# A change to a kernel

A Trainium2 kernel in raw Bass. Each change is traced through the code before it is run; then its result is given, and at the end why.

## The inputs

From the reference program:

~~~python
kernel_name = 'mk_rec_standalone_d1_rec_r8_ae1014'
_drawn_inputs = setup_inputs
def setup_inputs(seed: int=0):
    np.random.seed(seed)
    _w = jnp.asarray
    def _rec_inputs():
        import jax
        import jax.numpy as jnp
        _rk = jax.random.key(seed)
        r_x0 = -0.000520686 + 1.00062 * jax.random.normal(jax.random.fold_in(_rk, 1), (2048, 32, 32), jnp.float32)
        return r_x0
    r_x0 = _rec_inputs()
    def _L0_rec_setup():
        import jax, jax.numpy as jnp
        import numpy as np
        B, M, D = (256, 32, 32)
        H1, H2 = (128, 64)
        def _cin_layer(x0, x, kernel):
            m = x0.shape[1]
            h_prev = x.shape[1]
            W = kernel.reshape(m, h_prev, kernel.shape[1])
            return jnp.einsum('bmd,bhd,mho->bod', x0, x, W)
        key = jax.random.key(seed)
        ks = jax.random.split(key, 5)
        x0 = jax.random.normal(ks[0], (B, M, D), dtype=jnp.float32)
        k1 = jax.random.normal(ks[1], (M * M, M), dtype=jnp.float32) * 0.05
        k2 = jax.random.normal(ks[2], (M * M, H1), dtype=jnp.float32) * 0.05
        k3 = jax.random.normal(ks[3], (M * H1, H2), dtype=jnp.float32) * 0.05
        kf = jax.random.normal(ks[4], (M + H1 + H2, 1), dtype=jnp.float32) * 0.05
        return {'x0': x0, 'k1': k1, 'k2': k2, 'k3': k3, 'kf': kf}
    _L0_rec_all = _L0_rec_setup()
    _L0_rec_in = {k: v for k, v in _L0_rec_all.items() if k in ('k1', 'k2', 'k3', 'kf')}
    del _L0_rec_all
    return {'r_x0': r_x0, 'L0_rec_k1': _L0_rec_in['k1'], 'L0_rec_k2': _L0_rec_in['k2'], 'L0_rec_k3': _L0_rec_in['k3'], 'L0_rec_kf': _L0_rec_in['kf']}
def setup_inputs(seed=0):
    import zlib
    import numpy as np
    out = dict(_drawn_inputs(seed))
    spreads = {}
    factors = {}
    for name, (base, spread) in spreads.items():
        noise = np.random.default_rng([zlib.crc32(name.encode()), seed]).standard_normal(out[name].shape)
        drawn = base * np.exp(spread * noise) if base else spread * noise
        out[name] = jnp.asarray(drawn.astype(out[name].dtype))
    for name, factor in factors.items():
        out[name] = (out[name] * factor).astype(out[name].dtype)
    return out
~~~

## The kernel

This version passes the check below.

~~~python
from contextlib import ExitStack
import numpy as np
import concourse.bass as bass
from concourse import mybir
F32 = mybir.dt.float32
BF16 = mybir.dt.bfloat16
ALU = mybir.AluOpType
ACT = mybir.ActivationFunctionType
AX = mybir.AxisListType
B, M, D = 2048, 32, 32
H1, H2 = 128, 64
G = M
Q = 4
P = Q * M
CHUNK = 512
CHUNKS = 4
SLAB = CHUNKS * CHUNK
SLABS = B * D // SLAB
PAIR = SLAB // 2
BCH = CHUNK // D
WRAP = 2 * M
NBUF = 4
PARTS = 3
K3_PARTS = 4
ZERO, A, B_, C = (0, 0), (9, 2), (6, 6), (7, 8)
UV, UW, VW, WW = range(4)
TILES = 4
FIRST = {UV: (ZERO, A), UW: (ZERO, B_), VW: (A, C), WW: (B_, C)}
SECOND = {UW: (ZERO, C), VW: (A, B_)}
HALFWAY = slice((Q - 1) * M, P)
def index(pair, q, i):
    return tuple((i + first + step * q) % M for first, step in pair)
def rows_of_tables():
    orders = [[index(FIRST[t], q, i) for q in range(Q) for i in range(M)] for t in range(TILES)]
    rows = [[a * M + c for a, c in o] for o in orders] + [[c * M + a for a, c in o] for o in orders]
    return np.array(rows + [[(p % M) * (M + 1) for p in range(P)]])
def selections():
    pick = np.zeros((M, Q, M), np.float32)
    fold = np.zeros((Q, M, M), np.float32)
    home, fix = {}, np.zeros((P, 2, 2, P), np.float32)
    for q in range(Q):
        for i in range(M):
            for m in index((B_, C), q, i):
                pick[m, q, i] += 1
                fold[q, i, m] += 1
            for n, t in enumerate((UV, WW)):
                home[frozenset(index(FIRST[t], q, i))] = (n, q * M + i)
    for source, t in enumerate((UW, VW)):
        for q in range(Q):
            for i in range(M):
                n, row = home[frozenset(index(SECOND[t], q, i))]
                fix[q * M + i, n, source, row] += 1
    return (np.tile(pick.reshape(M, P), (CHUNKS, 1)),
            np.concatenate([fix.reshape(P, 4 * P), fold.reshape(P, M)], axis=1))
def last_of(kf3):
    kz = np.zeros((P, 3 * M), np.float32)
    kz[0:H2, M] = kz[H2:, M + 1] = kf3
    kz[:, 2 * M:] = np.tile(np.eye(M, dtype=np.float32), (Q, 1))
    return kz
def wait(engine, semaphore, value):
    if not isinstance(value, int) or value > 0:
        engine.wait_ge(semaphore, value)
def cin_kernel(nc, u_rows, v_rows, x_chunks, k1g, k2t, k3p, kz, kf, pick, fixes, out, t_tab):
    with ExitStack() as ctx:
        def sb(name, shape, dt=F32):
            return ctx.enter_context(nc.sbuf_tensor(name, shape, dt))
        def pb(name, shape):
            return ctx.enter_context(nc.psum_tensor(name, shape, F32))
        def sem(name):
            return ctx.enter_context(nc.semaphore(name))
        us = [sb(f"u_{n}", [P, SLAB]) for n in range(NBUF)]
        vs = [sb(f"v_{n}", [P, SLAB]) for n in range(NBUF)]
        xc = [sb(f"xc_{n}", [P, CHUNK]) for n in range(NBUF)]
        split = [sb(f"split_{p}", [P, PARTS, CHUNK], BF16) for p in range(2)]
        low = [sb(f"low_{p}", [P, CHUNK]) for p in range(2)]
        feat = [sb(f"feat_{p}", [P, SLAB]) for p in range(2)]
        prod = [sb(f"prod_{p}", [P, TILES, SLAB]) for p in range(2)]
        ysb = [sb(f"ysb_{p}", [P, CHUNK]) for p in range(2)]
        xy = [sb(f"xy_{p}", [P, CHUNK]) for p in range(2)]
        k3s = us[NBUF - 1][:].rearrange("p (k h) -> p k h", h=H1)
        k2s = vs[NBUF - 1][:, 0:M * G]
        kzs = sb("kzs", [P, 3 * M])
        vts = sb("vts", [P, H1])
        idle = sb("idle", [P, CHUNK], BF16)
        vk = sb("vk", [H1, M + 1])
        ts = sb("ts", [M + 1, M * G])
        k1s = sb("k1s", [P, 2 * TILES + 1, G])
        tl = sb("tl", [P, TILES, G])
        tr = sb("tr", [P, TILES, G])
        td = sb("td", [M, G])
        w = sb("w", [P, TILES, 2 * G])
        wf = sb("wf", [P, G])
        kf1 = sb("kf1", [P, 1])
        pick32 = sb("pick32", [P, P])
        picks = sb("picks", [P, P], BF16)
        fixs = sb("fixs", [P, 4 * P + M])
        ones = sb("ones", [P, CHUNKS])
        sums = sb("sums", [P, SLABS * BCH])
        result = sb("result", [CHUNKS, SLABS * BCH])
        acc = [[pb(f"acc_{p}_{h}", [P, CHUNK]) for h in range(2)] for p in range(2)]
        rot = pb("rot", [P, SLAB])
        vt_ps, v_ps = acc[0][1][:, 0:H1], acc[1][1][:, 0:M]
        t_ps = [acc[0][1][2 * M * n:2 * M * n + M + 1, :] for n in range(2)]
        fixes_ps = [acc[1][h][:, 0:2 * G].rearrange("p (n g) -> p n g", g=G) for h in range(2)]
        fold_ps = [acc[1][0][2 * M:3 * M, 2 * G:3 * G], acc[1][1][0:M, 2 * G:3 * G]]
        k2_in, kf2_in, kf1_in = (sem(n) for n in ("k2_in", "kf2_in", "kf1_in"))
        kz_in, k3_in = sem("kz_in"), [sem(f"k3_in{n}") for n in range(K3_PARTS)]
        pick_in, fix_in, k1_in = sem("pick_in"), sem("fix_in"), sem("k1_in")
        first_in = [sem(f"first_in{half}") for half in range(2)]
        uv_in = [sem(f"uv_in{n}") for n in range(NBUF)]
        xc_in = [sem(f"xc_in{n}") for n in range(NBUF)]
        feat_in = [sem(f"feat_in{p}") for p in range(2)]
        t_out, t_first_in, t_last_in, td_in, lin_in = (
            sem(n) for n in ("t_out", "t_first_in", "t_last_in", "td_in", "lin_in"))
        stored = sem("stored")
        cleared, idle_ready, ones_ready = sem("cleared"), sem("idle_ready"), sem("ones_ready")
        vt_ready, vts_ready, v_done, v_ready = (sem(n) for n in ("vt_ready", "vts_ready", "v_done", "v_ready"))
        t_ready, ts_ready = sem("t_ready"), sem("ts_ready")
        w_ready = [sem(f"w_ready{h}") for h in range(2)]
        fix_ready = [sem(f"fix_ready{h}") for h in range(2)]
        fixed = [sem(f"fixed{h}") for h in range(2)]
        fold_ready = [sem(f"fold_ready{h}") for h in range(2)]
        wf_ready = [sem(f"wf_ready{h}") for h in range(2)]
        picks_ready = sem("picks_ready")
        high_ready, mid_ready = sem("high_ready"), sem("mid_ready")
        low_ready, split_ready = sem("low_ready"), sem("split_ready")
        rot_ready = sem("rot_ready")
        uv_ready = sem("uv_ready")
        squares_ready = sem("squares_ready")
        products_ready = sem("products_ready")
        feat_ready = sem("feat_ready")
        acc_ready = sem("acc_ready")
        y_ready = sem("y_ready")
        xy_ready = sem("xy_ready")
        sums_ready = sem("sums_ready")
        logits_ready, result_ready = sem("logits_ready"), [sem(f"result_ready{n}") for n in range(2)]
        block = ctx.enter_context(nc.Block())
        def rows_of(x, s, rows, columns, first=0, width=None):
            return bass.AP(tensor=x.tensor, offset=s * (P * columns) + first,
                           ap=[[columns, rows], [1, width or columns]])
        def table(left, right):
            (a, da), (c, dc) = left, right
            return bass.AP(tensor=t_tab.tensor, offset=(a * WRAP + c) * G,
                           ap=[[(da * WRAP + dc) * G, Q], [(WRAP + 1) * G, M], [1, G]])
        def store_t(engine, copy):
            engine.dma_start(whole[copy * M:(copy + 1) * M, :].rearrange("p (copy n) -> p copy n", copy=2),
                             ts[0:M, :].rearrange("p (one n) -> p one n", one=1).to_broadcast([M, 2, M * G])
                             ).then_inc(t_out, 16)
        def pair(n):
            return slice(n * PAIR, (n + 1) * PAIR)
        def chunk(c):
            return slice(c * CHUNK, (c + 1) * CHUNK)
        def quad(c):
            return slice(c * M, (c + 1) * M)
        whole = t_tab.rearrange("p m g -> p (m g)")
        K3_COUNT = M // 2 // K3_PARTS
        LOGIT_PARTS = [(0, SLABS - 1), (SLABS - 1, SLABS)]
        @block.sync
        def _(sp):
            def load_xc(s, n):
                sp.dma_start(xc[n][:], rows_of(x_chunks, s, P, CHUNK)).then_inc(xc_in[n], 16)
            def load(s, n):
                sp.dma_start(us[n][:], rows_of(u_rows, s, P, SLAB)).then_inc(uv_in[n], 16)
                sp.dma_start(vs[n][:], rows_of(v_rows, s, P, SLAB)).then_inc(uv_in[n], 16)
            for n in range(K3_PARTS):
                ks = slice(n * K3_COUNT, (n + 1) * K3_COUNT)
                sp.dma_start(k3s[:, ks, :], k3p[:, ks, :]).then_inc(k3_in[n], 16)
            sp.dma_start(k2s, k2t).then_inc(k2_in, 16)
            load_xc(0, 0)
            sp.dma_start(k1s[:], k1g).then_inc(k1_in, 16)
            for r, x in ((us, u_rows), (vs, v_rows)):
                sp.dma_start(r[0][:, pair(1)], rows_of(x, 0, P, SLAB, PAIR, PAIR)).then_inc(first_in[1], 16)
            sp.dma_start(fixs[:], fixes).then_inc(fix_in, 16)
            load_xc(1, 1)
            sp.wait_ge(ts_ready, 2)
            store_t(sp, 0)
            for r, x in ((us, u_rows), (vs, v_rows)):
                sp.dma_start(r[0][:, pair(0)], rows_of(x, 0, P, SLAB, 0, PAIR)).then_inc(first_in[0], 16)
            sp.wait_ge(t_out, 32)
            sp.dma_start(tl[:, UW, :], table(*FIRST[UW])).then_inc(t_first_in, 16)
            sp.dma_start(tr[:, UW, :], table(*FIRST[UW][::-1])).then_inc(t_first_in, 16)
            sp.dma_start(tl[:, WW, :], table(*FIRST[WW])).then_inc(t_last_in, 16)
            sp.dma_start(tr[:, WW, :], table(*FIRST[WW][::-1])).then_inc(t_last_in, 16)
            load(1, 1)
            for s in range(2, NBUF):
                load_xc(s, s)
                load(s, s)
            def fetch(s, n):
                sp.wait_ge(split_ready, s - NBUF + 1)
                load_xc(s, n)
                read = 4 * (s - NBUF + 1)
                sp.wait_ge(uv_ready, read)
                sp.wait_ge(products_ready, read)
                sp.wait_ge(feat_ready, s - NBUF + 1)
                load(s, n)
            for n in range(NBUF):
                fetch(NBUF + n, n)
            with sp.Fori(2, SLABS // NBUF) as it:
                for n in range(NBUF):
                    fetch(NBUF * it + n, n)
            for n, (s0, s1) in enumerate(LOGIT_PARTS):
                sp.wait_ge(result_ready[n], 1)
                sp.dma_start(bass.AP(tensor=out.tensor, offset=s0 * CHUNKS * BCH,
                                     ap=[[BCH, CHUNKS], [CHUNKS * BCH, s1 - s0], [1, BCH]]),
                             result[:, s0 * BCH:s1 * BCH].rearrange("c (s n) -> c s n", n=BCH)).then_inc(stored, 16)
            sp.wait_ge(stored, 32)
        @block.scalar
        def _(act):
            def square_w(s, p, n):
                nc.scalar.activation(prod[p][:, WW, pair(n)], rot[:, pair(n)], ACT.Square).then_inc(squares_ready, 1)
            def square_fields(s, p, n):
                wait(act, acc_ready, s - 1)
                nc.scalar.activation(feat[p][:], us[n][:], ACT.Square).then_inc(feat_ready, 1)
            def place_fields(s, p):
                fields = bass.AP(tensor=u_rows.tensor, offset=s * (P * SLAB), ap=[[SLAB, M], [1, SLAB]])
                act.wait_ge(feat_ready, s + 1)
                act.dma_start(feat[p][quad(1), :], fields).then_inc(feat_in[p], 16)
            def split_high(s, p, n):
                wait(act, rot_ready, s - 1)
                nc.scalar.activation(split[p][:, 0, :], xc[n][:], ACT.Copy).then_inc(high_ready, 1)
            def split_mid(s, p):
                act.wait_ge(low_ready, s + 1)
                nc.scalar.activation(split[p][:, 1, :], low[p][:], ACT.Copy).then_inc(mid_ready, 1)
            def take_y(s, p):
                act.wait_ge(acc_ready, s + 1)
                wait(act, xy_ready, s - 1)
                nc.scalar.activation(ysb[p][:], acc[p][1][:], ACT.Identity, bias=kf1[:]).then_inc(y_ready, 1)
            act.dma_start(kzs[:], kz).then_inc(kz_in, 16)
            act.dma_start(vk[:, M:M + 1], kf[M:M + H1, :]).then_inc(kf2_in, 16)
            act.dma_start(kf1[:], bass.AP(tensor=kf.tensor, offset=0, ap=[[0, CHUNKS], [1, M], [1, 1]])
                          ).then_inc(kf1_in, 16)
            act.dma_start(pick32[:], pick).then_inc(pick_in, 16)
            act.wait_ge(xc_in[0], 16)
            split_high(0, 0, 0)
            split_mid(0, 0)
            act.wait_ge(t_ready, 1)
            nc.scalar.copy(ts[:, CHUNK:], t_ps[1]).then_inc(ts_ready, 1)
            act.wait_ge(ts_ready, 2)
            store_t(act, 1)
            act.wait_ge(rot_ready, 1)
            square_w(0, 0, 0)
            act.wait_ge(xc_in[1], 16)
            split_high(1, 1, 1)
            act.wait_ge(t_out, 32)
            act.dma_start(tl[:, VW, :], table(*FIRST[VW])).then_inc(t_first_in, 16)
            act.dma_start(tr[:, VW, :], table(*FIRST[VW][::-1])).then_inc(t_first_in, 16)
            act.wait_ge(products_ready, 2)
            square_w(0, 0, 1)
            split_mid(1, 1)
            act.dma_start(tl[:, UV, :], table(*FIRST[UV])).then_inc(t_last_in, 16)
            act.dma_start(tr[:, UV, :], table(*FIRST[UV][::-1])).then_inc(t_last_in, 16)
            act.wait_ge(cleared, 1)
            act.dma_start(wf[quad(1), :], ts[M:M + 1, :]).then_inc(lin_in, 16)
            for half in range(2):
                act.wait_ge(first_in[half], 32)
            square_fields(0, 0, 0)
            place_fields(0, 0)
            act.wait_ge(kf1_in, 16)
            def step(it, n):
                s = NBUF * it + n
                p, q = n % 2, (n + 1) % 2
                if not isinstance(s, int) or s >= 1:
                    take_y(s - 1, q)
                if not isinstance(s, int) or s + 1 < SLABS:
                    act.wait_ge(rot_ready, s + 2)
                    wait(act, acc_ready, s)
                    square_w(s + 1, q, 0)
                    m, turn = (n + 1) % NBUF, it + (n + 1) // NBUF
                    wait(act, uv_in[m], 32 * turn + (32 if m else 0))
                    if not isinstance(s, int) or s + 2 < SLABS:
                        after = (n + 2) % NBUF
                        act.wait_ge(xc_in[after], 16 * (it + (n + 2) // NBUF + 1))
                        split_high(s + 2, p, after)
                    square_fields(s + 1, q, m)
                    act.wait_ge(products_ready, 4 * (s + 1) + 2)
                    square_w(s + 1, q, 1)
                    place_fields(s + 1, q)
                    if not isinstance(s, int) or s + 2 < SLABS:
                        split_mid(s + 2, p)
            for n in range(NBUF):
                step(0, n)
            with act.Fori(1, SLABS // NBUF - 1) as it:
                for n in range(NBUF):
                    step(it, n)
            for n in range(NBUF):
                step(SLABS // NBUF - 1, n)
            take_y(SLABS - 1, (SLABS - 1) % 2)
            s0, s1 = LOGIT_PARTS[0]
            act.wait_ge(logits_ready, 1)
            nc.scalar.copy(result[:, s0 * BCH:s1 * BCH], rot[0:CHUNKS, s0 * BCH:s1 * BCH]).then_inc(result_ready[0], 1)
        @block.gpsimd
        def _(pool):
            def multiply_uv(p, n, half):
                nc.gpsimd.tensor_tensor(prod[p][:, UV, pair(half)], us[n][:, pair(half)], vs[n][:, pair(half)],
                                        ALU.mult).then_inc(uv_ready, 2)
            def split_rest(s, p, n):
                pool.wait_ge(high_ready, s + 1)
                nc.gpsimd.tensor_tensor(low[p][:], xc[n][:], split[p][:, 0, :], ALU.subtract).then_inc(low_ready, 1)
                pool.wait_ge(mid_ready, s + 1)
                nc.gpsimd.tensor_tensor(split[p][:, 2, :], low[p][:], split[p][:, 1, :], ALU.subtract
                                        ).then_inc(split_ready, 1)
            pool.wait_ge(k1_in, 16)
            nc.gpsimd.tensor_tensor(w[:, :, 0:G], k1s[:, 0:TILES, :], k1s[:, TILES:2 * TILES, :], ALU.add
                                    ).then_inc(w_ready[0], 1)
            pool.wait_ge(first_in[1], 32)
            multiply_uv(0, 0, 1)
            pool.wait_ge(first_in[0], 32)
            multiply_uv(0, 0, 0)
            pool.wait_ge(t_out, 32)
            pool.dma_start(td[:], bass.AP(tensor=t_tab.tensor, offset=0,
                                          ap=[[(WRAP + 1) * G, M], [1, G]])).then_inc(td_in, 16)
            pool.wait_ge(wf_ready[1], 1)
            def step(it, n):
                s = NBUF * it + n
                if isinstance(s, int) and s + 1 == SLABS:
                    return
                m, turn = (n + 1) % NBUF, it + (n + 1) // NBUF
                wait(pool, uv_in[m], 32 * turn + (32 if m else 0))
                wait(pool, acc_ready, s)
                for half in range(2):
                    multiply_uv((n + 1) % 2, m, half)
                if not isinstance(s, int) or s + 2 < SLABS:
                    split_rest(s + 2, n % 2, (n + 2) % NBUF)
            for n in range(NBUF):
                step(0, n)
            with pool.Fori(1, SLABS // NBUF - 1) as it:
                for n in range(NBUF):
                    step(it, n)
            for n in range(NBUF):
                step(SLABS // NBUF - 1, n)
        @block.vector
        def _(dve):
            nc.vector.memset(idle[:], 0.0).then_inc(idle_ready, 1)
            nc.vector.memset(wf[:], 0.0).then_inc(cleared, 1)
            nc.vector.memset(ones[:], 0.0).then_inc(ones_ready, 1)
            dve.wait_ge(ones_ready, 1)
            for c in range(CHUNKS):
                nc.vector.memset(ones[quad(c), c:c + 1], 1.0).then_inc(ones_ready, 1)
            dve.wait_ge(vt_ready, 1)
            nc.vector.tensor_copy(vts[:], vt_ps).then_inc(vts_ready, 1)
            dve.wait_ge(v_done, 1)
            nc.vector.tensor_copy(vk[:, 0:M], v_ps).then_inc(v_ready, 1)
            def split_low(s):
                dve.wait_ge(high_ready, s + 1)
                nc.vector.tensor_tensor(low[s][:], xc[s][:], split[s][:, 0, :], ALU.subtract).then_inc(low_ready, 1)
            def split_last(s):
                dve.wait_ge(mid_ready, s + 1)
                nc.vector.tensor_tensor(split[s][:, 2, :], low[s][:], split[s][:, 1, :], ALU.subtract
                                        ).then_inc(split_ready, 1)
            def columns(h):
                return slice(h * G, (h + 1) * G)
            def add_tables(h, tiles, left, right):
                nc.vector.tensor_tensor(w[:, tiles, columns(h)], left, right, ALU.add).then_inc(w_ready[h], 1)
            def halve(h, left, count):
                dve.wait_ge(w_ready[h], count)
                nc.vector.tensor_copy(w[HALFWAY, VW, columns(h)], left).then_inc(w_ready[h], 1)
            def subtract_fixes(h, count):
                dve.wait_ge(w_ready[h], count)
                dve.wait_ge(fix_ready[h], 2)
                for n, t in enumerate((UV, WW)):
                    nc.vector.tensor_tensor(w[:, t, columns(h)], w[:, t, columns(h)], fixes_ps[h][:, n, :],
                                            ALU.subtract).then_inc(fixed[h], 1)
                dve.wait_ge(fixed[h], 2)
                nc.vector.tensor_scalar(w[:, WW, columns(h)], w[:, WW, columns(h)], 0.5, None, ALU.mult
                                        ).then_inc(fixed[h], 1)
            def fold_squares(h, rows, given):
                dve.wait_ge(fold_ready[h], 1)
                dve.wait_ge(cleared, 1)
                nc.vector.tensor_tensor(wf[rows, :], given, fold_ps[h], ALU.subtract).then_inc(wf_ready[h], 1)
            def multiply_w(s, p, n, halves=(1, 0)):
                for half in halves:
                    if isinstance(s, int) and s == 0:
                        dve.wait_ge(first_in[half], 32)
                    if half == 0:
                        dve.wait_ge(squares_ready, 2 * s + 1)
                    for t, r in ((UW, us), (VW, vs)):
                        nc.vector.tensor_tensor(prod[p][:, t, pair(half)], rot[:, pair(half)], r[n][:, pair(half)],
                                                ALU.mult).then_inc(products_ready, 1)
            def multiply_xy(s, p):
                dve.wait_ge(y_ready, s + 1)
                wait(dve, sums_ready, s - 1)
                nc.vector.tensor_tensor(xy[p][:], acc[p][0][:], ysb[p][:], ALU.mult).then_inc(xy_ready, 1)
                dve.wait_ge(xy_ready, s + 1)
                nc.vector.tensor_reduce(sums[:, bass.ds(s * BCH, BCH)], xy[p][:].rearrange("p (b d) -> p b d", d=D),
                                        AX.X, ALU.add).then_inc(sums_ready, 1)
            split_low(0)
            dve.wait_ge(t_ready, 1)
            nc.vector.tensor_copy(ts[:, 0:CHUNK], t_ps[0]).then_inc(ts_ready, 1)
            split_last(0)
            dve.wait_ge(pick_in, 16)
            nc.vector.tensor_copy(picks[:], pick32[:]).then_inc(picks_ready, 1)
            halve(0, k1s[HALFWAY, VW, :], 1)
            dve.wait_ge(rot_ready, 1)
            multiply_w(0, 0, 0, (1,))
            subtract_fixes(0, 2)
            split_low(1)
            fold_squares(0, quad(2), k1s[quad(2), 2 * TILES, :])
            multiply_w(0, 0, 0, (0,))
            split_last(1)
            dve.wait_ge(t_first_in, 16 * 4)
            add_tables(1, slice(UW, VW + 1), tl[:, UW:VW + 1, :], tr[:, UW:VW + 1, :])
            halve(1, tl[HALFWAY, VW, :], 1)
            dve.wait_ge(t_last_in, 16 * 4)
            for t in (UV, WW):
                add_tables(1, t, tl[:, t, :], tr[:, t, :])
            subtract_fixes(1, 4)
            dve.wait_ge(td_in, 16)
            fold_squares(1, quad(0), td[:])
            def step(it, n):
                s = NBUF * it + n
                p, q = n % 2, (n + 1) % 2
                if not isinstance(s, int) or s >= 1:
                    multiply_xy(s - 1, q)
                if not isinstance(s, int) or s + 1 < SLABS:
                    dve.wait_ge(rot_ready, s + 2)
                    m, turn = (n + 1) % NBUF, it + (n + 1) // NBUF
                    wait(dve, uv_in[m], 32 * turn + (32 if m else 0))
                    multiply_w(s + 1, q, m)
            for n in range(NBUF):
                step(0, n)
            with dve.Fori(1, SLABS // NBUF - 1) as it:
                for n in range(NBUF):
                    step(it, n)
            for n in range(NBUF):
                step(SLABS // NBUF - 1, n)
            multiply_xy(SLABS - 1, (SLABS - 1) % 2)
            s0, s1 = LOGIT_PARTS[1]
            dve.wait_ge(logits_ready, 2)
            nc.vector.tensor_copy(result[:, s0 * BCH:s1 * BCH], rot[0:CHUNKS, CHUNK:CHUNK + (s1 - s0) * BCH]
                                  ).then_inc(result_ready[1], 1)
        @block.tensor
        def _(pe):
            def rotate(p):
                for part in range(PARTS):
                    for c in range(CHUNKS):
                        mm = nc.tensor.matmul(rot[:, chunk(c)], picks[quad(c), :], split[p][quad(c), part, :],
                                              start=(part == 0), stop=(part == PARTS - 1))
                mm.then_inc(rot_ready, 1)
            def contract(s, h, p, tiles, first, count=None):
                for t in tiles:
                    if t == UV:
                        pe.wait_ge(uv_ready, 4 * s + 4)
                    elif t == WW:
                        pe.wait_ge(squares_ready, 2 * s + 2)
                    else:
                        pe.wait_ge(products_ready, 4 * s + (3 if t == UW else 4))
                    if h == 1 and t == VW and count is not None:
                        pe.wait_ge(feat_ready, s + 1)
                        pe.wait_ge(feat_in[p], count)
                    for c in range(CHUNKS):
                        nc.tensor.matmul(acc[p][h][quad(c), :], w[:, t, h * G:(h + 1) * G], prod[p][:, t, chunk(c)],
                                         start=(t == first), stop=False, skip_group_check=True)
            def features(p):
                for h, rows in ((0, slice(2 * M, 4 * M)), (1, slice(0, 2 * M))):
                    for c in range(CHUNKS):
                        mm = nc.tensor.matmul(acc[p][h][quad(c), :], wf[rows, :], feat[p][rows, chunk(c)], start=False,
                                              stop=True, skip_group_check=True)
                mm.then_inc(acc_ready, 1)
            def fixes_of(h):
                for n in range(2):
                    for source, t in enumerate((UW, VW)):
                        at = (2 * n + source) * P
                        mm = nc.tensor.matmul(fixes_ps[h][:, n, :], fixs[:, at:at + P], w[:, t, h * G:(h + 1) * G],
                                              start=(source == 0), stop=(source == 1))
                    mm.then_inc(fix_ready[h], 1)
            def fold(h):
                pe.wait_ge(fixed[h], 3)
                nc.tensor.matmul(fold_ps[h], fixs[:, 4 * P:], w[:, WW, h * G:(h + 1) * G], start=True, stop=True
                                 ).then_inc(fold_ready[h], 1)
            def logits(n):
                s0, s1 = LOGIT_PARTS[n]
                nc.tensor.matmul(rot[0:CHUNKS, n * CHUNK:n * CHUNK + (s1 - s0) * BCH], ones[:],
                                 sums[:, s0 * BCH:s1 * BCH], start=True, stop=True).then_inc(logits_ready, 1)
            def keep_clock_up(bank, times):
                with pe.Fori(0, times):
                    for _ in range(4):
                        nc.tensor.matmul(bank[:], idle[:, 0:P], idle[:], start=True, stop=True)
            pe.wait_ge(idle_ready, 1)
            keep_clock_up(acc[0][0], 2)
            pe.wait_ge(kz_in, 16)
            for n in range(K3_PARTS):
                pe.wait_ge(k3_in[n], 16)
                for j in range(K3_COUNT):
                    k = n * K3_COUNT + j
                    mm = nc.tensor.matmul(vt_ps[quad(j), :], kzs[:, M - 2 * k:2 * M - 2 * k], k3s[:, k, :],
                                          start=(n == 0), stop=(n == K3_PARTS - 1), skip_group_check=True)
            mm.then_inc(vt_ready, 1)
            pe.wait_ge(vts_ready, 1)
            nc.tensor.matmul(v_ps, vts[:], kzs[:, 2 * M:], start=True, stop=True).then_inc(v_done, 1)
            pe.wait_ge(v_ready, 1)
            pe.wait_ge(kf2_in, 16)
            pe.wait_ge(k2_in, 16)
            for n in range(2):
                mm = nc.tensor.matmul(t_ps[n], vk[:], k2s[:, n * CHUNK:(n + 1) * CHUNK], start=True, stop=True)
            mm.then_inc(t_ready, 1)
            pe.wait_ge(picks_ready, 1)
            pe.wait_ge(split_ready, 1)
            rotate(0)
            pe.wait_ge(w_ready[0], 2)
            pe.wait_ge(fix_in, 16)
            fixes_of(0)
            pe.wait_ge(ts_ready, 2)
            keep_clock_up(acc[0][1], 2)
            fold(0)
            contract(0, 0, 0, (WW, UV), WW)
            pe.wait_ge(split_ready, 2)
            pe.wait_ge(products_ready, 4)
            rotate(1)
            contract(0, 0, 0, (UW, VW), WW)
            pe.wait_ge(w_ready[1], 2)
            fixes_of(1)
            contract(0, 1, 0, (UW, VW), UW)
            fold(1)
            contract(0, 1, 0, (UV, WW), UW)
            pe.wait_ge(feat_ready, 1)
            pe.wait_ge(feat_in[0], 16)
            for h in range(2):
                pe.wait_ge(wf_ready[h], 1)
            pe.wait_ge(lin_in, 16)
            features(0)
            def step(it, n):
                s = NBUF * it + n
                p = n % 2
                if not isinstance(s, int) or s + 1 < SLABS:
                    pe.wait_ge(split_ready, s + 2)
                    pe.wait_ge(products_ready, 4 * s + 4)
                    pe.wait_ge(squares_ready, 2 * s + 2)
                    rotate((n + 1) % 2)
                wait(pe, xy_ready, s - 1)
                for h in range(2):
                    contract(s, h, p, (UV, WW, UW, VW), UV, 32 * it + 16 * (n // 2 + 1))
                features(p)
            for n in range(1, NBUF):
                step(0, n)
            with pe.Fori(1, SLABS // NBUF - 1) as it:
                for n in range(NBUF):
                    step(it, n)
            for n in range(NBUF):
                step(SLABS // NBUF - 1, n)
            pe.wait_ge(ones_ready, 1 + CHUNKS)
            pe.wait_ge(sums_ready, SLABS - 1)
            logits(0)
            pe.wait_ge(sums_ready, SLABS)
            logits(1)
def kernel(r_x0, L0_rec_k1, L0_rec_k2, L0_rec_k3, L0_rec_kf):
    import concourse.bacc as bacc
    from concourse.bass_utils import run_bass_kernel_spmd
    x = np.asarray(r_x0).transpose(1, 0, 2).reshape(M, SLABS, SLAB).transpose(1, 0, 2)
    pick, fixes = selections()
    def shifted(shift):
        first, step = shift
        return np.ascontiguousarray(x[:, [(i + first + step * q) % M for q in range(Q) for i in range(M)]])
    arrays = {
        "u_rows": shifted(ZERO),
        "v_rows": shifted(A),
        "x_chunks": np.ascontiguousarray(x.reshape(SLABS, M, CHUNKS, CHUNK).transpose(0, 2, 1, 3)),
        "k1g": np.ascontiguousarray(np.asarray(L0_rec_k1)[rows_of_tables()].transpose(1, 0, 2)),
        "k2t": np.ascontiguousarray(np.asarray(L0_rec_k2).T),
        "k3p": np.ascontiguousarray(np.asarray(L0_rec_k3).reshape(M // 2, 2, H1, H2).transpose(1, 3, 0, 2)
                                    ).reshape(P, M // 2, H1),
        "kz": last_of(np.asarray(L0_rec_kf)[M + H1:, 0]),
        "kf": np.ascontiguousarray(L0_rec_kf),
        "pick": pick,
        "fixes": fixes,
    }
    nc = bacc.Bacc("TRN2", target_bir_lowering=False, num_devices=1)
    ins = [nc.dram_tensor(n, a.shape, mybir.dt.from_np(a.dtype), kind="ExternalInput").ap()
           for n, a in arrays.items()]
    out = nc.dram_tensor("logit", (B, 1), F32, kind="ExternalOutput").ap()
    t_tab = nc.dram_tensor("t_tab", (WRAP, WRAP, G), F32, kind="Internal").ap()
    cin_kernel(nc, *ins, out, t_tab)
    return run_bass_kernel_spmd(nc, [arrays], core_ids=[0]).results[0]["logit"]
~~~

## The check

Each version is built for the chip and then run in the instruction-level simulator with its race detector on. The run must end, and the outputs must be finite and agree with the reference within bounds. A version can fail by a data race, a semaphore race, a deadlock, NaN or inf, wrong values, a read of memory that it has not written, or a refusal by the build. The simulator fills memory that was never written with NaN and refuses most reads of bytes that still belong to an earlier tile. The race detector takes semaphore waits and drains, with what follows from them, as order. Queue order serves between TensorE's matmuls and transposes, except in the row-tile case below; on another engine it does not order a compute instruction's write after an earlier compute instruction's read, whatever the distance. It also counts as data races, when nothing orders them, two engines on one PSUM bank and 32-partition quadrant, reads included; two matmuls from different row tiles of one tiling mode into one bank and quadrant; and two Pool instructions in which different Q7 cores both read or both write the same 16 partitions, the cores being counted from each operand's start partition. A wait on an engine's compute instruction covers its earlier compute instructions. Most reads of SBUF or PSUM bytes last written under another tensor's name are refused, padding included.

## Change 1, to the kernel above

~~~diff
--- before.py
+++ after.py
@@ -181,10 +181,11 @@
             sp.dma_start(tr[:, UW, :], table(*FIRST[UW][::-1])).then_inc(t_first_in, 16)
             sp.dma_start(tl[:, WW, :], table(*FIRST[WW])).then_inc(t_last_in, 16)
             sp.dma_start(tr[:, WW, :], table(*FIRST[WW][::-1])).then_inc(t_last_in, 16)
+            load_xc(2, 2)
             load(1, 1)
-            for s in range(2, NBUF):
-                load_xc(s, s)
-                load(s, s)
+            load(2, 2)
+            load_xc(3, 3)
+            load(3, 3)
             def fetch(s, n):
                 sp.wait_ge(split_ready, s - NBUF + 1)
                 load_xc(s, n)
@@ -253,8 +254,11 @@
             act.dma_start(wf[quad(1), :], ts[M:M + 1, :]).then_inc(lin_in, 16)
             for half in range(2):
                 act.wait_ge(first_in[half], 32)
+            act.wait_ge(xc_in[2], 16)
+            split_high(2, 0, 2)
             square_fields(0, 0, 0)
             place_fields(0, 0)
+            split_mid(2, 0)
             act.wait_ge(kf1_in, 16)
             def step(it, n):
                 s = NBUF * it + n
@@ -267,7 +271,7 @@
                     square_w(s + 1, q, 0)
                     m, turn = (n + 1) % NBUF, it + (n + 1) // NBUF
                     wait(act, uv_in[m], 32 * turn + (32 if m else 0))
-                    if not isinstance(s, int) or s + 2 < SLABS:
+                    if not isinstance(s, int) or 1 <= s < SLABS - 2:
                         after = (n + 2) % NBUF
                         act.wait_ge(xc_in[after], 16 * (it + (n + 2) // NBUF + 1))
                         split_high(s + 2, p, after)
@@ -275,7 +279,7 @@
                     act.wait_ge(products_ready, 4 * (s + 1) + 2)
                     square_w(s + 1, q, 1)
                     place_fields(s + 1, q)
-                    if not isinstance(s, int) or s + 2 < SLABS:
+                    if not isinstance(s, int) or 1 <= s < SLABS - 2:
                         split_mid(s + 2, p)
             for n in range(NBUF):
                 step(0, n)
@@ -309,6 +313,7 @@
             pool.wait_ge(t_out, 32)
             pool.dma_start(td[:], bass.AP(tensor=t_tab.tensor, offset=0,
                                           ap=[[(WRAP + 1) * G, M], [1, G]])).then_inc(td_in, 16)
+            split_rest(2, 0, 2)
             pool.wait_ge(wf_ready[1], 1)
             def step(it, n):
                 s = NBUF * it + n
@@ -319,7 +324,7 @@
                 wait(pool, acc_ready, s)
                 for half in range(2):
                     multiply_uv((n + 1) % 2, m, half)
-                if not isinstance(s, int) or s + 2 < SLABS:
+                if not isinstance(s, int) or 1 <= s < SLABS - 2:
                     split_rest(s + 2, n % 2, (n + 2) % NBUF)
             for n in range(NBUF):
                 step(0, n)
~~~

### Trace

1. The hunks in order.
 - SP: `load_xc(2, 2)` moves ahead of `load(1, 1)`, and the loop over slabs 2 and 3 is unrolled (`xc[2]`, `xc[3]`, `us`, `vs`, `xc_in`, `uv_in`).
 - ACT prologue: adds `act.wait_ge(xc_in[2], 16)`, `split_high(2, 0, 2)` before `square_fields(0, 0, 0)`, and `split_mid(2, 0)` after `place_fields(0, 0)` (`split[0]`, `low[0]`, `high_ready`, `mid_ready`).
 - ACT step: the split of slab s+2 is skipped at s = 0; the upper bound is rewritten as `s < SLABS - 2`.
 - Pool prologue: `split_rest(2, 0, 2)` goes in before `pool.wait_ge(wf_ready[1], 1)` (`low[0]`, `split[0]`, `low_ready`, `split_ready`).
 - Pool step: the same skip at s = 0.

2. SP loads. The new order is xc 2, uv 1, uv 2, xc 3, uv 3. Each buffer has its own semaphore: `xc_in[2]` gets 16 once, and `uv_in[1..3]` get 32 each. `us[3]` and `vs[3]`, which alias `k3s` and `k2s`, are still filled after `sp.wait_ge(t_out, 32)`, which follows the PE reads of those weights through `ts_ready`. `xc[2]` has no earlier user. This hunk closes.

3. Trip counts. SLABS = 2048·32/2048 = 32. Prologue slabs 0, 1 and 2 are split outside the steps. Step s = 0 now splits nothing, s = 1 splits slab 3, a middle trip s = 12 splits slab 14, s = 29 splits slab 31, and s = 30 splits nothing. In the `Fori`, s starts at 4 and is not an int, so the split always runs. ACT and Pool skip the same trip, so `high_ready`, `mid_ready`, `low_ready` and `split_ready` each reach 32. No count is lost or doubled.

4. Does `split_high(2, 0, 2)` overwrite `split[0]` while `rotate(0)` reads it? `wait(act, rot_ready, s - 1)` is a wait for 1, and `mm.then_inc(rot_ready, 1)` sits on the last matmul of `rotate(0)`. The Trainium skill states that matmuls complete in program order, so all of that rotation's reads are done. It closes.

5. Does Pool overwrite `low[0]` under a reader? The readers are ACT `split_mid(0, 0)` and DVE `split_last(0)`. Pool waits `high_ready` ≥ 3. That third increment follows `rot_ready` ≥ 1, which follows PE's `split_ready` ≥ 1, which follows `split_last(0)`, which follows `mid_ready` ≥ 1. Both readers are covered. Pool's read of `xc[2]` is covered because ACT waited on `xc_in[2]` first. Operands are SBUF with matching shapes, already used in the step form.

6. Deadlock? ACT issues `split_high(2)`, `square_fields`, `place_fields`, then waits `low_ready` ≥ 3. Pool supplies that after `high_ready` ≥ 3 and DVE's two increments; Pool then waits `mid_ready` ≥ 3, which ACT gives. Before this, Pool needs `first_in` and `t_out`, neither of which needs Pool's new work. The `xc_in[2]` load comes after SP's `t_out` wait, fed by both `store_t` calls already issued. The DVE needs ACT's `squares_ready` 1 and `mid_ready` 2, both issued earlier in ACT's queue. There is no cycle.

7. Can `low_ready` mix increments? They are DVE slab 0, DVE slab 1, Pool slab 2. ACT's `split_mid(1, 1)` waits for 2, and it stands before `split_high(2, 0, 2)` in ACT's queue. Pool's increment follows `high_ready` = 3, so that wait has passed by then. The value 2 can only come from DVE's pair. `high_ready` and `mid_ready` are raised by ACT alone at this stage, in queue order. All three close.

8. Can `split_ready` mix increments? The early increments are DVE `split_last(0)`, DVE `split_last(1)`, and now Pool's second operation of `split_rest(2, 0, 2)`. PE waits `pe.wait_ge(split_ready, 2)` before `rotate(1)`, meaning slab 1 is split. The question is whether anything places DVE's `split_last(1)` before Pool's increment.

9. Pool's predecessors: `k1_in`, `first_in`, `t_out` ≥ 32, `high_ready` ≥ 3, `mid_ready` ≥ 3. What ACT has waited for by `split_mid(2, 0)`: `xc_in[0]`, `low_ready` ≥ 1, `t_ready` ≥ 1, `ts_ready` ≥ 2, `rot_ready` ≥ 1, `xc_in[1]`, `t_out`, `act.wait_ge(products_ready, 2)`, `low_ready` ≥ 2 (DVE's `split_low(1)`), `cleared`, `first_in`, `xc_in[2]`, `feat_ready` ≥ 1, `low_ready` ≥ 3. The furthest DVE instruction in this list is `split_low(1)`.

10. DVE after `split_low(1)` runs `fold_squares(0, ...)`, which waits on `fold_ready[0]` from PE, behind `keep_clock_up(acc[0][1], 2)` and `fold(0)`. Then it runs `multiply_w(0, 0, 0, (0,))`, two half-slab products, and only then `split_last(1)`. Nothing in step 9 waits on any of these. So Pool's slab 2 increment may come first, making `split_ready` 2 from slabs 0 and 2.

11. Did the earlier text order it? Slab 2's `split_rest` ran inside `step(0, 0)`, after `pool.wait_ge(wf_ready[1], 1)`. That increment is on DVE's `fold_squares(1, ...)`, which is after `split_last(1)` in DVE's order. The new placement is ahead of that wait, so the edge is gone.

12. Does another PE wait rescue `rotate(1)`? The next is `pe.wait_ge(products_ready, 4)`. The fourth product is the VW one of half 0, issued on DVE just before `split_last(1)`, so it does not cover the write to `split[1][:, 2, :]`. `rotate(1)` would then read part 2 of `split[1]`, possibly unwritten. The unordered write and read follow from the ambiguous wait.

13. Remaining place: SP's `fetch(5, 1)` waits `split_ready` ≥ 2, with the same ambiguity. Its overwrite of `xc[1]` is still safe, since `fetch(4, 0)` waited `products_ready` ≥ 4, which is after `split_low(1)`, and that operation is after `split_high(1)`. The wait for 1 in `fetch(4, 0)` is sound: Pool's increment depends on `rot_ready` 1 and hence on `split_last(0)`. Waits for 3 and more need all three increments.

14. Weighing. The loads, buffer reuse, trip counts and deadlock checks close. The one fault is that `split_ready` ≥ 2 can be met by DVE's `split_last(1)` or by Pool's `split_rest(2, 0, 2)`, two engines with no order between them. This missing order is certain on the text; a stale or NaN read of `split[1]` occurs only on a timing where Pool is early. The data race on `split[1]` is the same fault's second face. The forecast is a semaphore race on `split_ready`.

Verdict before the run: it fails with a semaphore race (chance of passing: 5 in 100).

### Result

The version failed with a semaphore race.

~~~text
SemaphoreRace: Pool (I-515) increments semaphore 152:split_ready from 2 to 3 and is not ordered after PE (I-982)'s wait for it >= 2, which can be met by DVE (I-669) (incremented it to 2) and also by this update: on hardware the wait may pass after either.
~~~

## Trying a fix

Step 10 found it: Pool I-515, the second operation of `split_rest(2, 0, 2)`, has no order after DVE I-669, `split_last(1)`, which PE I-982's wait for `split_ready` >= 2 needs. A Pool wait for both DVE increments supplies that order and keeps the early split.

~~~diff
--- before.py
+++ after.py
@@ -314,4 +314,5 @@
             pool.dma_start(td[:], bass.AP(tensor=t_tab.tensor, offset=0,
                                           ap=[[(WRAP + 1) * G, M], [1, G]])).then_inc(td_in, 16)
+            pool.wait_ge(split_ready, 2)
             split_rest(2, 0, 2)
             pool.wait_ge(wf_ready[1], 1)
~~~

Before the new wait passes, only `split_last(0)` and `split_last(1)` can raise `split_ready`, so Pool's third increment follows both that PE and `fetch(5, 1)` count. The new risk is a deadlock. DVE reaches `split_last(1)` through `fold_ready[0]`, `first_in`, `squares_ready` and `mid_ready` 2; none needs Pool's blocked work, since the `w_ready[0]`, `uv_ready` and `td` instructions precede it. ACT blocks for `low_ready` 3 only after `mid_ready` 2. A pass is very likely. Chance of passing: 93 in 100.

The patched version passed the check.

The pass confirms that Pool's wait for both DVE increments of `split_ready` cures the fault and brings no deadlock; the patched version was not run on a chip. The wait also holds the first subtraction, and with it ACT at `low_ready` 3, although only the second operation raises `split_ready`. A wait between the two would order enough, but was not run.

## Why change 1 failed

The check's rule decides the case: an increment that a wait did not count, but by which the wait can also be met, has to be ordered after the wait, or after the increments that the wait counted. Before the change, `pool.wait_ge(wf_ready[1], 1)` stood ahead of slab 2's `split_rest` and gave the second kind of order.

By the code a chip is exposed too: `products_ready` 4 precedes `split_last(1)`, so if Pool's increment comes early `rotate(1)` could read `split[1][:, 2, :]` before it is written. That bad timing was not run.

The trace in hindsight. Steps 8 to 12 decided it, and steps 9 to 11 hold: Pool's predecessors end at `split_low(1)`, `split_last(1)` is later on DVE, and the `wf_ready[1]` order is gone. The message settles the doubt of step 8. The stale read in step 12 follows from the code but was not reported. The patched version removes it, since `split_ready` can reach 2 only through DVE's pair, and it removes the ambiguity that step 13 found in `fetch(5, 1)`.

To carry over. When an increment is hoisted above a wait, check whether that wait was what ordered it after another engine's increments of the same counting semaphore, or after the wait that counts them, and recheck each low threshold that it could now meet.
